# A change to a kernel

A Trainium2 kernel in raw Bass. Each change is traced through the code before it is run; then its result is given, and at the end why.

## The inputs

The reference program's inputs, by name, type and shape:

~~~text
x: float32 [2, 512, 512]
ctx_1024: float32 [2, 1024, 256]
mask_BxS2_bf1: bool [2, 1024]
L0_attn_W_in: float32 [512, 512]
L0_attn_W_out: float32 [512, 512]
L0_attn_log_A: float32 [32, 16]
L0_attn_W_dt: float32 [32, 512]
L0_attn_b_dt: float32 [32]
L0_xattn_Wq: float32 [512, 2048]
L0_xattn_Wk: float32 [256, 1024]
L0_xattn_Wv: float32 [256, 1024]
L0_xattn_Wo: float32 [2048, 512]
L0_ffn_norm1_w: float32 [512]
L0_ffn_norm2_w: float32 [512]
L0_ffn_wq: float32 [512, 2048]
L0_ffn_wk: float32 [512, 512]
L0_ffn_wv: float32 [512, 512]
L0_ffn_wo: float32 [2048, 512]
L0_ffn_gate_w: float32 [512, 8]
L0_ffn_w1: float32 [8, 512, 1024]
L0_ffn_w3: float32 [8, 512, 1024]
L0_ffn_w2: float32 [8, 1024, 512]
~~~

## The kernel

This version passes the check below. Parts that the changes do not touch are left out, as marked.

~~~python
from contextlib import ExitStack
import concourse.bass as bass
import numpy as np
from concourse import mybir
F32 = mybir.dt.float32
F16 = mybir.dt.float16
U8 = mybir.dt.uint8
U32 = mybir.dt.uint32
I32 = mybir.dt.int32
ALU = mybir.AluOpType
ACT = mybir.ActivationFunctionType
AX_X = mybir.AxisListType.X
P = 128
B, S, D = 2, 512, 512
T = B * S
NT = T // P
TPB = S // P
DC = D // P
S2, DCTX = 1024, 256
HD = 128
# ... lines 21 to 24 left out
E, F = 8, 1024
# ... lines 26 to 28 left out
PAIRS = ((0, 0), (0, 1), (1, 0))
# ... lines 30 to 40 left out
        held.append(nc.alloc_semaphore(name=name))
# ... lines 42 to 45 left out
def split_banks(nc, sem, jobs, bank, ident, name):
# ... lines 47 to 49 left out
        wait, blocks, _, _ = jobs[n]
# ... lines 51 to 53 left out
        for src, off, rows, cols in blocks:
            last = nc.tensor.transpose(bank[n % nb][0:cols, off:off + rows], src, ident[0:rows, 0:rows])
        last.then_inc(tr_done, 1)
    def act_job(act, n):
        _, _, hi, _ = jobs[n]
        act.wait_ge(tr_done, n + 1)
        nc.scalar.copy(hi[0], hi[1](bank[n % nb])).then_inc(hi_done, 1)
    def dve_job(dve, n):
        _, _, hi, lo = jobs[n]
# ... lines 63 to 65 left out
def phase_ssm(nc, X, XT, CT, x, ctxt, mask, W_in, W_out, log_A, W_dt, b_dt, consts, rope_in, weights, fetch, spare, wide, first):
    identF, causal, maskb, flag, ropeC, ropeS, zeros = consts
    WPraw, WP, wp_arrived = weights
    with ExitStack() as st:
        sem = phase_semaphores(nc, st)
        def sb(name, shape, dt):
            return st.enter_context(nc.sbuf_tensor(name, shape, dt))
        def pb(name, shape):
            return st.enter_context(nc.psum_tensor(name, shape, F32))
# ... lines 75 to 107 left out
        bank = [pb(f"bank{i}", [P, 512]) for i in range(8)]
# ... lines 109 to 130 left out
        half_done, stats_done, mv_done, ve_done, rstd_done, shift_done, ln_done = (
            sem("half_done"), sem("stats_done"), sem("mv_done"), sem("ve_done"), sem("rstd_done"),
            sem("shift_done"), sem("ln_done"))
# ... lines 134 to 139 left out
        jobs = []
# ... lines 141 to 185 left out
        def _(pool):
# ... lines 187 to 208 left out
            def row_scale(i):
                pool.wait_ge(mv_done, i + 1)
                nc.gpsimd.tensor_scalar(ve[:, i:i + 1], mv[:, i, 1:2], EPS, 1.0, ALU.add, ALU.mult).then_inc(ve_done, 1)
                pool.wait_ge(ve_done, i + 1)
                nc.gpsimd.tensor_tensor(rstd[:, i:i + 1], ve[:, i:i + 1], half[:], ALU.pow).then_inc(rstd_done, 1)
                pool.wait_ge(rstd_done, i + 1)
                nc.gpsimd.tensor_scalar(shift[:, i:i + 1], mv[:, i, 0:1], rstd[:, i:i + 1], -1.0, ALU.mult,
                                        ALU.mult).then_inc(shift_done, 1)
# ... lines 217 to 238 left out
        def _(pe):
# ... lines 240 to 277 left out
            def output(i):
                if i % TPB == 0:
                    pe.wait_ge(ys_lo, DC * (i // TPB + 1))
                    pe.wait_ge(dec_done, 2 * DC)
                if i >= 4:
                    pe.wait_ge(y_added, i - 3)
                for q, (hy, hw) in enumerate(PAIRS):
                    for k in range(DC):
                        last = nc.tensor.matmul(OUTB[i % 4][:, :], YST[:, hy, k, i * P:(i + 1) * P],
                                                woutT[:, hw, k, :], start=(q + k == 0), stop=(q == 2 and k == DC - 1))
                last.then_inc(y_ready, 1)
# ... lines 289 to 392 left out
        def _(dve):
# ... lines 394 to 438 left out
            nc.vector.tensor_tensor(WZ[:, 1], as_dt(bank[3]), WZ[:, 0], ALU.subtract).then_inc(wz_lo, 1)
# ... lines 440 to 470 left out
def phase_norm(nc, name, X, identF, XT=None, norm_w=None, layer=True, out=None, keep=None,
               rows=None, fetch=(), landed=()):
    with ExitStack() as st:
        sem = phase_semaphores(nc, st)
        def sb(n, shape, dt):
            return st.enter_context(nc.sbuf_tensor(f"{name}_{n}", shape, dt))
# ... lines 477 to 482 left out
        ms = sb("ms", [P, NT], F32)
        me = sb("me", [P, NT], F32)
        rr = sb("rr", [P, NT], F32)
        wb = sb("wb", [P, D], F32)
        XR = 4 if rows is None else NT
        xw = sb("xw", [P, 4, D], F32) if rows is None else rows
        bank = [st.enter_context(nc.psum_tensor(f"{name}_bank{i}", [P, 512], F32)) for i in range(4)]
# ... lines 490 to 492 left out
        kept = s("kept")
        ms_done, me_done, rr_done, xw_done, out_done = (
            s("ms_done"), s("me_done"), s("rr_done"), s("xw_done"), s("out_done"))
        rms = norm_w is not None
        jobs = []
# ... lines 498 to 504 left out
        tr_pe, tr_act, tr_dve, tr_lo = split_banks(nc, sem, jobs, bank, identF, name)
        block = st.enter_context(nc.Block())
        @block.sync
        def _(sp):
            if rms:
                sp.dma_start(wb[:], norm_w.partition_broadcast(P)).then_inc(w_in, 16)
                sp.wait_ge(w_in, 16)
            for dst, src, arrived in fetch:
                sp.dma_start(dst, src).then_inc(arrived, 16)
            for arrived, count in landed:
                sp.wait_ge(arrived, count)
            if keep is not None:
                for i in range(NT):
                    sp.wait_ge(ln_done, i + 1)
                    sp.dma_start(keep[:, i, :], X[:, i, :]).then_inc(kept, 16)
                sp.wait_ge(kept, 16 * NT)
# ... lines 521 to 526 left out
        def _(pool):
            nc.gpsimd.memset(half[:], -0.5).then_inc(half_done, 1)
            pool.wait_ge(half_done, 1)
            for i in range(NT + 4):
# ... lines 531 to 536 left out
                if rms and 0 <= n < NT:
                    pool.wait_ge(ms_done, n + 1)
                    nc.gpsimd.tensor_scalar(me[:, n:n + 1], ms[:, n:n + 1], 1.0 / D, EPS, ALU.mult, ALU.add).then_inc(me_done, 1)
                    pool.wait_ge(me_done, n + 1)
                    nc.gpsimd.tensor_tensor(rr[:, n:n + 1], me[:, n:n + 1], half[:], ALU.pow).then_inc(rr_done, 1)
# ... lines 542 to 546 left out
        def _(act):
            if rms:
                for i in range(NT):
                    if layer:
                        act.wait_ge(ln_done, i + 1)
                    if i >= 2:
                        act.wait_ge(ms_done, i - 1)
                    nc.scalar.activation(sq[:, i % 2, :], X[:, i, :], ACT.Square, accum_out=ms[:, i:i + 1]).then_inc(ms_done, 1)
# ... lines 555 to 562 left out
        def _(dve):
            for i in range(NT + 6):
# ... lines 565 to 575 left out
                if rms and 0 <= n < NT:
                    if n == 0:
                        dve.wait_ge(w_in, 16)
                    dve.wait_ge(rr_done, n + 1)
# ... lines 580 to 583 left out
                    nc.vector.scalar_tensor_tensor(out=xw[:, n % XR, :], in0=X[:, n, :], scalar=rr[:, n:n + 1], in1=wb[:],
                                                   op0=ALU.mult, op1=ALU.mult).then_inc(xw_done, 1)
# ... lines 586 to 588 left out
def attention_weights(nc, st, name, groups, KC, Wq, Wk, Wv):
# ... lines 590 to 592 left out
    arrived = nc.alloc_semaphore(name=f"{name}_first_in")
# ... lines 594 to 602 left out
def attention(nc, name, X, XT, KVT, identF, weights, Wq, Wk, Wv, Wo, kv_heads, groups, keys, mask_of, flag, rope, ready=False, tail=None,
              clear=(), wo_raw=None, turned=None, route=None):
    NS = groups * TPB
    NBLK = keys // P
    NB = -(-NBLK // 4)
    KC = KVT.shape[2]
    WQ, WKV = DC * groups * HD, KC * HD
    causal = rope is not None
    JP, JO = 6, TPB
    JT = JP + JO
    NJ = 3
    BANK = ((0, 1, 2, 0, 1, 2, 0, 2, 1, 0), (2, 1, 0, 2, 1, 0, 2, 0, 1, 2))
# ... lines 615 to 617 left out
    NSC, SUM_LAG, LOW_LAG = (4, 1, 2) if causal else (2, 0, 1)
    TAIL = 6 if causal else 4
    LAG = 1 if causal else 0
    if causal:
        proj = [("q", g) for g in range(groups)] + [("k", 0), ("v", 0)]
        slots = {0: ([("proj", 0)], []), 1: ([("proj", 1)], []), 2: ([("proj", 2)], []), 4: ([("proj", 3)], []),
                 5: ([("proj", 4)], []), 6: ([("proj", 5)], []), 9: ([("wo", 0)], []), 11: ([("wo", 1)], []),
                 13: ([("wo", 2)], []), 14: ([("wo", 3)], [])}
    else:
        proj = [("q", 0), ("q", 1), ("k", 0), ("k", 1), ("v", 0), ("v", 1)]
# ... lines 628 to 633 stand in the diff
    def jobs_before(h):
        return JP if isinstance(h, int) and h == 0 else 2 * JP + JT * (h - 1)
    def jobs_back(h, k, last):
        if isinstance(h, int) and h == 1 and k < 2:
            return k + 1
        return 3 if last else (3, 3, 3, 3, 3, 3, 3, 2, 4, 3)[k]
    def projections_before(h):
        return jobs_before(h) if isinstance(h, int) and h <= 1 else jobs_before(h) - JO
# ... lines 642 to 648 stand in the diff
                    if jj == j and late in (None, place):
                        out.append((kind, i, jobs_before(h) + k, k))
                    k += 1
        return out
    with ExitStack() as st:
        sem = phase_semaphores(nc, st)
        def sb(n, shape, dt):
            return st.enter_context(nc.sbuf_tensor(f"{name}_{n}", shape, dt))
        def pb(n, shape):
            return st.enter_context(nc.psum_tensor(f"{name}_{n}", shape, F32))
# ... lines 659 to 665 left out
        SC = [sb(f"SC{i}", [P, keys], F32) for i in range(NSC)]
# ... lines 667 to 676 left out
        rA = [sb(f"rA{i}", [P, S if causal else 1], F32) for i in range(3)]
        rB = [sb(f"rB{i}", [P, S if causal else 1], F32) for i in range(3)]
        psS = [pb(f"psS{i}", [P, NB * 512]) for i in range(NSC)]
        psO = pb("psO", [P, 512])
        psJ = [pb(f"psJ{i}", [P, 512]) for i in range(NJ)]
# ... lines 682 to 686 left out
        wo_in, wo_hi, wo_done = s("wo_in"), s("wo_hi"), s("wo_done")
        scores_ready, masked, exp_done, recip_done, norm_done = (
            s("scores_ready"), s("masked"), s("exp_done"), s("recip_done"), s("norm_done"))
        scale_done, split_done = s("scale_done"), s("split_done")
        landed = [s(f"landed{t}") for t in range(TPB)]
        pv_ready, o_hi, o_lo = s("pv_ready"), s("o_hi"), s("o_lo")
# ... lines 693 to 699 stand in the diff
            xw = [SC[i][:, k * D:(k + 1) * D] for i in range(2) for k in range(2)]
# ... lines 701 to 708 stand in the diff
            as4 = lambda ap: ap[:, :].rearrange("p (k t) -> p k t", k=DC)
            norm_jobs = [((xw_done, i + 1), [(xw[i % 4][:, k * P:(k + 1) * P], k * P, P, P) for k in range(DC)],
                          (XT[:, 0, :, i * P:(i + 1) * P], as4), (XT[:, 1, :, i * P:(i + 1) * P], as4)) for i in range(NT)]
            norm_pe, norm_act, norm_dve, norm_lo = split_banks(nc, sem, norm_jobs, wide_bank, identF, f"{name}_norm")
            next_pieces = [(WN[:, :, c:c + 512], WNraw[:, c:c + 512]) for c in range(0, WN.shape[2], 512)]
            last_h = 2 * kv_heads - 1
# ... lines 715 to 732 stand in the diff
        pool_passed, dve_passed, sp_passed = s("pool_passed"), s("dve_passed"), s("sp_passed")
        wp_pieces = [(WP[:, :, c:c + 512], WPraw[:, c:c + 512]) for c in range(0, WQ + 2 * WKV, 512)]
        wo_pieces = [(WO[:, :, g, :], WOraw[:, g, :]) for g in range(groups)]
        NWP, NWO = len(wp_pieces), len(wo_pieces)
        WP0 = 0 if ready else NWP
        def step_pieces(kv, b, j, last_kv):
# ... lines 739 to 761 left out
        def _(sp):
# ... lines 763 to 766 left out
            def load_wo(kv):
                wait_from(sp, wo_done, kv * NWO)
                sp.dma_start(WOraw, Wo[bass.ds(kv * (groups * HD), groups * HD), :].rearrange(
                    "(g p) d -> p g d", p=P)).then_inc(wo_in, 16)
            def half(h, kv, b, first, last):
                for j in range(NS):
# ... lines 773 to 776 left out
                    sp.wait_ge(split_done, n + 1)
# ... lines 778 to 782 left out
                    if b == 0 and j == 0:
                        if not first:
                            load_wo(kv)
                        if not (isinstance(kv, int) and kv == kv_heads - 1):
                            load_wp(kv)
                        elif tail is not None:
                            sp.dma_start(wb[:], norm_w.partition_broadcast(P)).then_inc(wb_in, 16)
                            for dst, src, arrived in next_loads:
                                sp.dma_start(dst, src).then_inc(arrived, 16)
# ... lines 792 to 804 stand in the diff
            mid = halves(half)
            lo, hi = next(mid)
            with sp.Fori(lo, hi) as kv:
                for b in range(B):
                    half(kv * 2 + b, kv, b, False, False)
            for _ in mid:
                pass
            if tail is not None:
                for t in range(TPB):
                    sp.wait_ge(landed[t], 16 * 2 * kv_heads * groups)
# ... lines 815 to 822 stand in the diff
                    sp.dma_start_transpose(out=XT[:, :, :, i * P:(i + 1) * P].rearrange("p l k t -> p (l k) t"),
                                           in_=XP[:, i].rearrange("p l d -> p (l d)")).then_inc(xt_in[i], 16)
                sp.wait_ge(zeroed, all_zeroed)
        @block.gpsimd
        def _(pool):
            def piece_low(what, i, n):
                (dst, src), hi_done, done = ((wp_pieces[i], wp_hi, wp_done) if what == "wp" else
                                             (wo_pieces[i], wo_hi, wo_done))
                pool.wait_ge(hi_done, n + 1)
                nc.gpsimd.tensor_tensor(dst[:, 1], src, dst[:, 0], ALU.subtract).then_inc(done, 1)
            def rope_sum(h, b, i, job):
                par = i % 3
                pool.wait_ge(job_free, job + 1)
                nc.gpsimd.tensor_tensor(rA[par][:], rA[par][:], rB[par][:], ALU.add).then_inc(rope_added, 1)
            def rope_low(h, b, i):
# ... lines 838 to 841 left out
                nc.gpsimd.tensor_tensor(dst[:, 1, :], rA[par][:], dst[:, 0, :], ALU.subtract).then_inc(rope_done, 1)
            def half(h, kv, b, first, last):
                for j in range(NS):
# ... lines 845 to 850 left out
                    wait_from(pool, split_done, n - 3)
# ... lines 852 to 858 left out
                    if last and tail is not None and 0 <= j - NWO < len(next_pieces):
                        dst, src = next_pieces[j - NWO]
                        pool.wait_ge(next_hi, j - NWO + 1)
                        nc.gpsimd.tensor_tensor(dst[:, 1], src, dst[:, 0], ALU.subtract).then_inc(next_lo, 1)
# ... lines 863 to 870 left out
            lo, hi = next(mid)
# ... lines 872 to 876 left out
            if tail is not None:
                nc.gpsimd.memset(half_power[:], -0.5).then_inc(half_done, 1)
                pool.wait_ge(half_done, 1)
                def both_scales(n, a, e):
                    pool.wait_ge(mv_done, e)
                    nc.gpsimd.tensor_scalar(me[:, a:e], mv[:, a:e, 1], 1.0 + EPS, EPS * EPS, ALU.mult,
                                            ALU.add).then_inc(me_done, 1)
                    pool.wait_ge(me_done, n + 1)
                    nc.gpsimd.tensor_tensor(rr[:, a:e], me[:, a:e], half_power[:, 0:e - a], ALU.pow).then_inc(rr_done, 1)
                def own_scale(n, a, e):
                    nc.gpsimd.tensor_scalar(ve[:, a:e], mv[:, a:e, 1], EPS, 1.0, ALU.add, ALU.mult).then_inc(ve_done, 1)
                    nc.gpsimd.tensor_scalar(negm[:, a:e], mv[:, a:e, 0], -1.0, 1.0, ALU.mult, ALU.mult).then_inc(negm_done, 1)
# ... lines 889 to 891 left out
                    pool.wait_ge(negm_done, n + 1)
                    nc.gpsimd.tensor_tensor(shift[:, a:e], negm[:, a:e], rstd[:, a:e], ALU.mult).then_inc(shift_done, 1)
# ... lines 894 to 901 left out
                pool.wait_ge(next_lo, len(next_pieces))
            if route is not None:
                pool.wait_ge(gw_in, 16)
                nc.gpsimd.tensor_copy(GWP[:, 0], GW[:]).then_inc(gw_hi, 1)
                nc.gpsimd.memset(half_power[:], -0.5).then_inc(half_done, 1)
                pool.wait_ge(gw_hi, 1)
                nc.gpsimd.tensor_tensor(GWP[:, 1], GW[:], GWP[:, 0], ALU.subtract).then_inc(gw_done, 1)
                pool.wait_ge(half_done, 1)
                def row_scale(n, a, e):
                    pool.wait_ge(ms_done, e)
# ... lines 912 to 920 stand in the diff
                kind, a = proj[i]
                wait_from(pe, job_free, job - back + 1)
                if kind == "q":
                    for q, (hw, hx) in enumerate(PAIRS):
                        for k in range(DC):
                            last = nc.tensor.matmul(bank[:, :], wq_v[:, hw, k, a, :], XT[:, hx, k, b * S:(b + 1) * S],
                                                    start=(q + k == 0), stop=(q == 2 and k == DC - 1))
                elif kind == "k":
                    for q, (hw, hx) in enumerate(PAIRS):
                        for k in range(KC):
                            last = nc.tensor.matmul(bank[:, :], wk_v[:, hw, k, :],
                                                    KVT[:, hx, k, b * keys + a * 512:b * keys + a * 512 + 512],
                                                    start=(q + k == 0), stop=(q == 2 and k == KC - 1))
                else:
                    for m in range(4):
                        at = b * keys + (4 * a + m) * P
                        for q, (hw, hx) in enumerate(PAIRS):
                            for k in range(KC):
                                last = nc.tensor.matmul(bank[:, m * P:(m + 1) * P], KVT[:, hx, k, at:at + P],
# ... lines 940 to 953 stand in the diff
                        last = nc.tensor.matmul(acc[t][:, :], OT[1][:, ho, g, t * P:(t + 1) * P], WO[:, hw, g, :],
                                                start=(g + q == 0), stop=(g == groups - 1 and q == 2))
                if gs[-1] == groups - 1:
                    last.then_inc(job_ready, 1)
            early = list(range(groups - 2 if causal else groups - 1))
            def first_parts():
                h = 2 * kv_heads - 1
                pe.wait_ge(wo_done, kv_heads * NWO)
                pe.wait_ge(o_lo, h * groups + len(early))
                pe.wait_ge(masked, (h + 1) * NS)
                for t in range(TPB):
                    if t:
                        pe.wait_ge(job_free, jobs_before(h) + t + 1)
# ... lines 967 to 976 left out
            def values(head, b, g):
                for t in range(TPB):
                    pe.wait_ge(landed[t], 16 * (head + 1))
                wait_from(pe, o_lo, head)
                for blk in range(NBLK):
                    c = blk * P if causal else 0
                    for q, (hv, hp) in enumerate(PAIRS):
                        last = nc.tensor.matmul(psO[:, c:], V[b][:, hv, blk, :], PT[g % NPT][:, blk, hp, c:],
                                                start=(blk + q == 0), stop=(blk == NBLK - 1 and q == 2))
                last.then_inc(pv_ready, 1)
            def jobs(h, kv, b, j, first, last, late):
                for kind, i, job, k in slot_jobs(h, j, first, last, late):
                    if kind == "proj":
                        if b == 1 and i == 0:
                            pe.wait_ge(wp_done, (kv + 1) * NWP + WP0)
# ... lines 992 to 998 stand in the diff
                    if j == 0:
                        pe.wait_ge(job_free, projections_before(h))
                        if causal:
                            pe.wait_ge(rope_done, (h + 1) * (JP - 1))
# ... lines 1003 to 1008 stand in the diff
                    jobs(h, kv, b, j, first, last, 1)
                    if last and j == NS + TAIL - 1 - TPB:
                        first_parts()
            wait_from(pe, wp_done, 0 if ready else WQ // 512)
            for i in range(JP):
                if i == min(i for i, (kind, _) in enumerate(proj) if kind != "q"):
# ... lines 1015 to 1017 left out
            lo, hi = next(mid)
# ... lines 1019 to 1023 left out
            o_all = 2 * kv_heads * groups
            if causal:
                pe.wait_ge(o_lo, o_all - 1)
                last_output(0, [groups - 2])
                last_output(1, [groups - 2])
                pe.wait_ge(o_lo, o_all)
                last_output(0, [groups - 1])
                for t in range(1, TPB):
                    if t + 1 < TPB:
# ... lines 1033 to 1047 stand in the diff
                pe.wait_ge(o_lo, o_all)
                last_output(0, [groups - 1])
                norm_pe(pe, 3)
                for t in range(1, TPB):
                    last_output(t, [groups - 1])
                for i in range(TPB, NT):
                    norm_pe(pe, i)
# ... lines 1055 to 1066 left out
        def _(act):
            def job_high(h, b, i, job, bank):
                act.wait_ge(job_ready, job + 1)
                nc.scalar.copy(job_view(i)(b, 0), bank[:, :]).then_inc(job_hi, 1)
            def rope_high(h, b, i):
# ... lines 1072 to 1075 left out
                nc.scalar.copy(dst[:, 0, :], rA[par][:]).then_inc(rope_hi, 1)
            short = [] if causal else [j for j, l in slots.items() if l[0][0][0] == "proj" and proj[l[0][0][1]][0] != "q"]
            def split_high(h, m, first):
# ... lines 1079 to 1081 left out
                if m >= NPN or not first:
                    act.wait_ge(landed[j % TPB], 16 * (h * groups + (m - NPN) // TPB + 1))
# ... lines 1084 to 1088 left out
            def jobs(h, b, j, first, last, late):
# ... lines 1090 to 1092 left out
            def half(h, kv, b, first, last):
                for j in range(NS + (TAIL if last else 0)):
# ... lines 1095 to 1099 left out
                    if j < NS:
                        w = width(j % TPB)
                        act.wait_ge(masked, n + 1)
                        nc.scalar.activation(SC[j % NSC][:, 0:w], SC[j % NSC][:, 0:w], ACT.Exp,
                                             bias=mn[:, j % 4:j % 4 + 1], scale=-1.0,
                                             accum_out=sm[:, j % 4:j % 4 + 1]).then_inc(exp_done, 1)
# ... lines 1106 to 1114 left out
                    if m % TPB == TPB - 1 and (m >= 0 or not first):
                        mb, mg = (b if m >= 0 else 1 - b), (m % NS) // TPB
                        act.wait_ge(pv_ready, h * groups + m // TPB + 1)
                        nc.scalar.activation(OT[mb][:, 0, mg, :], psO[:, :], ACT.Copy, scale=1.0 / PSCALE).then_inc(o_hi, 1)
                    jobs(h, b, j, first, last, 1)
                    piece = step_pieces(kv, b, j, last or isinstance(kv, int) and kv == kv_heads - 1)
                    if piece and piece[0] == "wp":
                        if piece[1] == 0:
                            act.wait_ge(wp_in, 48 * (kv + 1))
                            act.wait_ge(job_ready, jobs_before(h + 1) - (0 if first else JO))
                        piece_high(*piece[:2])
                    elif piece:
                        if piece[1] == 0:
                            act.wait_ge(wo_in, 16 * (kv + 1))
                            act.wait_ge(job_ready, jobs_before(h))
                        piece_high(*piece[:2])
                    if last and tail is not None and 0 <= j - NWO < len(next_pieces):
                        dst, src = next_pieces[j - NWO]
                        if j == NWO:
                            act.wait_ge(next_in, 16 * len(next_loads))
                        nc.scalar.copy(dst[:, 0], src).then_inc(next_hi, 1)
# ... lines 1136 to 1152 stand in the diff
            def norm_rows(i):
                act.wait_ge(centred, i + 1)
                act.wait_ge(rr_done, rr_after[i])
                nc.scalar.activation(xw[i % 4], xw[i % 4], ACT.Identity, scale=rr[:, i:i + 1]).then_inc(xw_done, 1)
            def norm_x(i):
                act.wait_ge(shift_done, shift_after[i])
                nc.scalar.activation(X[:, i, :], X[:, i, :], ACT.Identity, bias=shift[:, i:i + 1],
# ... lines 1160 to 1170 left out
            lo, hi = next(mid)
# ... lines 1172 to 1203 left out
        def _(dve):
            def job_low(h, b, i, job, bank):
                if plain(i):
                    dve.wait_ge(job_hi, plain_count(h, i))
                    dve.wait_ge(job_ready, job + 1)
# ... lines 1209 to 1213 left out
                dve.wait_ge(job_ready, job + 1)
                if i != 2:
                    wait_from(dve, rope_done, r - 1 if i < 2 else r - 2)
                else:
                    wait_from(dve, rope_done, r - 4)
# ... lines 1219 to 1223 left out
            def output_add(h, b, t, job, bank):
                dve.wait_ge(job_ready, job + 1)
                nc.vector.tensor_tensor(X[:, b * TPB + t, :], bank[:, :], X[:, b * TPB + t, :], ALU.add).then_inc(job_free, 1)
            def jobs(h, b, j, first, last, late):
# ... lines 1228 to 1235 left out
            def split_low(n, j):
# ... lines 1237 to 1240 left out
                nc.vector.scalar_tensor_tensor(out=PN[j % NPN][:, 0:w // P, 1, :], in0=by_block(SC[j % NSC], w),
                                               scalar=rs[:, j % 4:j % 4 + 1], in1=PN[j % NPN][:, 0:w // P, 0, :],
                                               op0=ALU.mult, op1=ALU.subtract).then_inc(split_done, 1)
# ... lines 1244 to 1248 left out
            def norm_centre(i):
                if i == 0:
                    dve.wait_ge(wb_in, 16)
                    dve.wait_ge(split_done, (last_h + 1) * NS)
                    dve.wait_ge(norm_done, (last_h + 1) * NS)
# ... lines 1254 to 1256 left out
                nc.vector.scalar_tensor_tensor(out=xw[i % 4], in0=X[:, i, :], scalar=mv[:, i, 0:1], in1=wb[:],
                                               op0=ALU.subtract, op1=ALU.mult).then_inc(centred, 1)
            def half(h, kv, b, first, last):
                for j in range(NS + (TAIL + VLAG if last else 0)):
                    n = h * NS + j
                    if j < NS:
# ... lines 1263 to 1265 left out
                        wait_from(dve, split_done, n - NSC + 1)
                        stand_apart(dve, dve_passed)
                        nc.vector.tensor_tensor_reduce(out=SC[j % NSC][:, 0:w], in0=psS[j % NSC][:, 0:w],
                                                       in1=mask_of(b, j % TPB), scale=-SCORE_SCALE, scalar=3e38,
                                                       op0=ALU.add, op1=ALU.min,
                                                       accum_out=mn[:, j % 4:j % 4 + 1]).then_inc(masked, 1)
# ... lines 1272 to 1281 left out
                    if m % TPB == TPB - 1 and (m >= 0 or not first):
                        mb, mg = (b if m >= 0 else 1 - b), (m % NS) // TPB
                        dve.wait_ge(o_hi, h * groups + m // TPB + 1)
                        nc.vector.scalar_tensor_tensor(out=OT[mb][:, 1, mg, :], in0=psO[:, :], scalar=1.0 / PSCALE,
                                                       in1=OT[mb][:, 0, mg, :], op0=ALU.mult,
                                                       op1=ALU.subtract).then_inc(o_lo, 1)
                    jobs(h, b, j, first, last, 1)
                    if last and tail is not None and j == NS:
                        for i in range(TPB):
# ... lines 1291 to 1299 stand in the diff
            def row_norm(i):
                dve.wait_ge(rr_done, rr_after[i])
                dve.wait_ge(job_free, last_job(i) + 1)
                nc.vector.scalar_tensor_tensor(out=XW[:, i, :], in0=X[:, i, :], scalar=rr[:, i:i + 1], in1=wb[:],
                                               op0=ALU.mult, op1=ALU.mult).then_inc(xw_done, 1)
# ... lines 1305 to 1326 stand in the diff
            lo, hi = next(mid)
            with dve.Fori(lo, hi) as kv:
                for b in range(B):
                    half(kv * 2 + b, kv, b, False, False)
            for _ in mid:
                pass
            if tail is not None:
                norm_dve(dve, 0)
                norm_dve(dve, 1)
            for t in range(TPB):
                h = 2 * kv_heads - 1
                output_add(h, 1, t, jobs_before(h) + JO + t, acc[t])
                if route is not None and t:
                    if t > 1:
                        row_low(TPB + t - 2)
                    row_norm(TPB + t - 1)
                if tail is not None:
                    norm_stats(TPB + t)
                    if t > 1:
                        norm_dve(dve, t + 2)
                    norm_centre(TPB + t)
                    if t < 2:
                        norm_dve(dve, t + 2)
            if route is not None:
# ... lines 1351 to 1359 stand in the diff
def w13_split_pieces(W13, W13raw):
    return [(W13[:, :, :, k, c:c + F // 2], W13raw[:, :, k, c:c + F // 2]) for c in (0, F // 2) for k in range(DC)]
def phase_route(nc, W13raw, W13, W2raw, w2_load, arrived, lg, top, idx, wts, p12, onehot, rank, row1, first_at, over):
    with ExitStack() as st:
        named = phase_semaphores(nc, st)
        sem = lambda n: named(f"route_{n}")
        def sb(n, shape, dt):
            return st.enter_context(nc.sbuf_tensor(f"route_{n}", shape, dt))
# ... lines 1368 to 1426 left out
        def _(dve):
# ... lines 1428 to 1433 left out
            nc.vector.tensor_tensor(dlt[:], top[:, :, 1], top[:, :, 0], ALU.subtract).then_inc(dlt_done, 1)
# ... lines 1435 to 1460 left out
def phase_moe_routed(nc, X, X2, XT, XW, XPF, XP, XG, YG, identF, w1, w3, w2, W13raw, W13, W2raw, W2, p12, wts, onehot,
                     rank, row1, first_at, arrived, spare, out):
    with ExitStack() as st:
        named = phase_semaphores(nc, st)
        sem = lambda n: named(f"rmoe_{n}")
        def sb(n, shape, dt):
            return st.enter_context(nc.sbuf_tensor(f"rmoe_{n}", shape, dt))
        def pb(n):
            return st.enter_context(nc.psum_tensor(f"rmoe_{n}", [P, 512], F32))
# ... lines 1470 to 1488 left out
        slots = sb("slots", [P, 2, NT], U32)
# ... lines 1490 to 1511 left out
        negm_done, shift_done = sem("negm_done"), sem("shift_done")
# ... lines 1513 to 1573 left out
        def _(pool):
# ... lines 1575 to 1579 left out
            for i in range(NT):
                nc.gpsimd.tensor_tensor(X[:, i, :], X[:, i, :], X2[:, i, :], ALU.add).then_inc(x_added, 1)
# ... lines 1582 to 1586 left out
            for r in range(CTL):
                pool.wait_ge(y_stored[r], 16 * (E - 1))
# ... lines 1589 to 1594 left out
            for i in range(NT):
                pool.wait_ge(mv_done, i + 1)
                nc.gpsimd.tensor_scalar(ve[:, i:i + 1], mv[:, i, 1:2], EPS, 1.0, ALU.add, ALU.mult).then_inc(ve_done, 1)
                nc.gpsimd.tensor_scalar(negm[:, i:i + 1], mv[:, i, 0:1], -1.0, 1.0, ALU.mult, ALU.mult).then_inc(negm_done, 1)
# ... lines 1599 to 1601 left out
                pool.wait_ge(negm_done, i + 1)
                nc.gpsimd.tensor_tensor(shift[:, i:i + 1], negm[:, i:i + 1], rstd[:, i:i + 1], ALU.mult).then_inc(shift_done, 1)
# ... lines 1604 to 1664 left out
        def _(act):
# ... lines 1666 to 1693 left out
            act.wait_ge(arrived[0], 16 * 2 * DC)
# ... lines 1695 to 1698 left out
            for i in range(NT):
                act.wait_ge(shift_done, i + 1)
# ... lines 1701 to 1703 left out
        def _(dve):
# ... lines 1705 to 1778 left out
            nc.vector.tensor_copy(slots[:], slotf[:]).then_inc(slots_done, 1)
# ... lines 1780 to 1789 left out
def phase_moe_dense(nc, X, X2, XT, wts, w1, w3, w2, W13raw, W13, W2raw, W2, scratch,
                    arrived):
    with ExitStack() as st:
        sem = phase_semaphores(nc, st)
        def sb(n, shape, dt):
            return st.enter_context(nc.sbuf_tensor(f"moe_{n}", shape, dt))
        def pb(n, shape):
            return st.enter_context(nc.psum_tensor(f"moe_{n}", shape, F32))
# ... lines 1798 to 1817 left out
        def _(sp):
# ... lines 1819 to 1824 left out
            sp.wait_ge(arrived[0], 16 * 2 * DC)
            sp.wait_ge(arrived[1], 16)
# ... lines 1827 to 1830 left out
        def _(pool):
# ... lines 1832 to 1863 left out
            for i in range(NT):
                nc.gpsimd.tensor_tensor(X[:, i, :], X[:, i, :], X2[:, i, :], ALU.add).then_inc(x_added, 1)
# ... lines 1866 to 1920 left out
def decoder_layer(nc, x, ctxt, mask, W_in, W_out, log_A, W_dt, b_dt, xWq, xWk, xWv, xWo, norm1_w, norm2_w, wq, wk, wv, wo,
                  gate_w, w1, w3, w2, rope_in, XG, YG, out):
    with ExitStack() as st:
        def sb(name, shape, dt):
            return st.enter_context(nc.sbuf_tensor(name, shape, dt))
        X = sb("X", [P, NT, D], F32)
        XT = sb("XT", [P, 2, DC, T], F16)
        identF = sb("identF", [P, P], F32)
        causal = sb("causal", [P, S], F32)
        flag = sb("flag", [P, B], F32)
# ... lines 1931 to 1937 stand in the diff
            at, w = (E - 1) * CAP + r * P, min(P, CAP - r * P)
            cleared.append((YG[at:at + w, :], zeros[0:w, :], zeroed))
        X2 = sb("X2", [P, NT, D], F32)[:]
        wide = sb("wide", [P, 2, NT, D], F32)[:]
        first = sb("first", [P, 2 * DC * F], F32)[:]
        XW, XPF = wide[:, 0], wide[:, 1]
        XP = XPF.rearrange("p t d -> p (t d)").bitcast(F16).rearrange("p (t l d) -> p t l d", l=2, d=D)
        W13raw = first.rearrange("p (i k f) -> p i k f", i=2, k=DC)
        OWN = DC * 4 * HD + 2 * DC * HD
        own_raw = first[:, 0:OWN]
        own_split = first[:, OWN:2 * OWN].bitcast(F16).rearrange("p (l c) -> p l c", l=2)
        own_wo = first[:, 2 * OWN:].rearrange("p (g d) -> p g d", d=D)
        own_in = nc.alloc_semaphore(name="sa_first_in")
        own_loads = [(dst, src, own_in) for dst, src in head_loads(own_raw, DC * 4 * HD, DC * HD, DC, 4, wq, wk, wv, 0)]
        lg = sb("lg", [P, NT, E], F32)
        top = sb("top", [P, NT, 8], F32)
        idx = sb("idx", [P, NT, 8], U32)
        arrived = [nc.alloc_semaphore(name=f"first_{w}_in") for w in ("w13", "w2")]
        next_loads = [(W13raw[:, i, k, :], w[0, k * P:(k + 1) * P, :], arrived[0])
                      for i, w in enumerate((w1, w3)) for k in range(DC)]
        with ExitStack() as cross:
            CT = cross.enter_context(nc.sbuf_tensor("CT", [P, 2, DCTX // P, B * S2], F16))
            maskb = cross.enter_context(nc.sbuf_tensor("maskb", [P, B, S2], F32))
            weights, loads = attention_weights(nc, cross, "xa", 2, DCTX // P, xWq, xWk, xWv)
            phase_ssm(nc, X, XT, CT, x, ctxt, mask, W_in, W_out, log_A, W_dt, b_dt,
# ... lines 1963 to 1973 stand in the diff
        wts = sb("wts", [P, NT, E], F32)
        p12 = sb("p12", [P, 2, NT], F32)
        onehot = sb("onehot", [P, 2, NT, E], F32)
        rank = sb("rank", [P, NT, E], F32)
        row1 = sb("row1", [P, CTL * P], F32)
        first_at = sb("first_at", [P, NT], F32)
        over = sb("over", [P, 1], I32)
        phase_route(nc, W13raw, W13, W2raw, (W2raw[:], w2[0].rearrange("(k p) d -> p k d", p=P), arrived[1]), arrived, lg,
# ... lines 1982 to 2016 left out
~~~

## The check

Each version is built for the chip and then run in the instruction-level simulator with its race detector on. The run must end, and the outputs must be finite and agree with the reference within bounds. A version can fail by a data race, a semaphore race, a deadlock, NaN or inf, wrong values, a read of memory that it has not written, or a refusal by the build. The simulator fills memory that was never written with NaN and refuses most reads of bytes that still belong to an earlier tile.

## Change 1, to the kernel above

~~~diff
--- before.py
+++ after.py
@@ -628,6 +628,8 @@
         slots = {0: ([("proj", 0)], []), 1: ([("proj", 1)], []), 2: ([("proj", 2)], []),
                  3: ([("proj", 3)], [("proj", 4)]), 4: ([("proj", 5)], []), 5: ([("wo", 0)], []),
                  6: ([("wo", 1)], []), 7: ([("wo", 2)], [("wo", 3)])}
+    late_slots = {7: ([("wo", 0)], []), 8: ([("wo", 1)], []), 9: ([("wo", 2)], []), 11: ([("wo", 3)], [])}
+    parts_at = {3: 0, 4: 1, 5: 2}
     assert len(proj) == JP and (not LAG or NS - 1 not in slots)
     last_proj_slot = max(j for j, l in slots.items() if any(k == "proj" for k, _ in l[0] + l[1]))
     first_piece = last_proj_slot + 1
@@ -642,7 +644,7 @@
     def slot_jobs(h, j, first, last, late=None):
         out, k = [], 0
         for jj in range(NS):
-            for place, jobs in enumerate(slots.get(jj, ([], []))):
+            for place, jobs in enumerate((late_slots if causal and last else slots).get(jj, ([], []))):
                 for kind, i in jobs:
                     if kind == "wo" and first or kind == "proj" and last:
                         continue
@@ -693,7 +695,7 @@
         job_ready, job_hi, job_free = s("job_ready"), s("job_hi"), s("job_free")
         rope_added, rope_hi, rope_done = s("rope_added"), s("rope_hi"), s("rope_done")
         if tail is not None:
-            norm_w, keep, (WNraw, WN, next_in), next_loads, wb = tail
+            norm_w, keep, (WNraw, WN, next_in), next_loads, wb, kept = tail
             stats, mv = sb("stats", [P, NT, 6], F32), sb("mv", [P, NT, 2], F32)
             half_power = sb("half_power", [P, TPB], F32)
             ve, rstd, negm, shift, me, rr = (sb(n, [P, NT], F32) for n in ("ve", "rstd", "negm", "shift", "me", "rr"))
@@ -701,8 +703,8 @@
             wide_bank = [psS[i][:, k * 512:(k + 1) * 512] for i in range(2) for k in range(2)][0:3]
             half_done, wb_in, stats_done, mv_done, ve_done, rstd_done, ln_done = (
                 s("half_done"), s("wb_in"), s("stats_done"), s("mv_done"), s("ve_done"), s("rstd_done"), s("ln_done"))
-            negm_done, shift_done, me_done, rr_done, centred, xw_done, kept, next_hi, next_lo = (
-                s("negm_done"), s("shift_done"), s("me_done"), s("rr_done"), s("centred"), s("xw_done"), s("kept"),
+            negm_done, shift_done, me_done, rr_done, centred, xw_done, next_hi, next_lo = (
+                s("negm_done"), s("shift_done"), s("me_done"), s("rr_done"), s("centred"), s("xw_done"),
                 s("next_hi"), s("next_lo"))
             rr_after = (1, 1, 1, 1, 2, 3, 4, 5)
             shift_after = (1, 1, 1, 1, 2, 2, 3, 3)
@@ -715,18 +717,19 @@
             def last_job(i):
                 return jobs_before(last_h) + (i if i < TPB else JO + i - TPB)
         if route is not None:
-            norm_w, XW, XP, gate_w, lg, top, idx, next_loads, zeroed, all_zeroed = route
+            norm_w, XW, XP, gate_w, lg, top, idx, next_loads, zeroed, all_zeroed, kept = route
             wb, GW, GWP = sb("wb", [P, D], F32), sb("GW", [P, DC, E], F32), sb("GWP", [P, 2, DC, E], F16)
             half_power = sb("half_power", [P, TPB], F32)
             ms, me, rr = (sb(n, [P, NT], F32) for n in ("ms", "me", "rr"))
-            psL = psS[0:B]
             wb_in, gw_in, gw_hi, gw_done, half_done = (
                 s("wb_in"), s("gw_in"), s("gw_hi"), s("gw_done"), s("half_done"))
             ms_done, me_done, rr_done, xw_done, xp_hi, xp_lo = (
                 s("ms_done"), s("me_done"), s("rr_done"), s("xw_done"), s("xp_hi"), s("xp_lo"))
             xt_in = [s(f"xt_in{i}") for i in range(NT)]
             logits_ready, lg_done, top_done, idx_done = s("logits_ready"), s("lg_done"), s("top_done"), s("idx_done")
-            rr_after = (1, 1, 1, 1, 2, 3, 4, 5)
+            rr_after = range(1, NT + 1)
+            square_at = (10, 11, 12, 14)
+            choice = [(0, 4, psS[0]), (4, 6, psS[1]), (6, 7, psS[2]), (7, 8, psO)]
             last_h = 2 * kv_heads - 1
             def last_job(i):
                 return jobs_before(last_h) + (i if i < TPB else JO + i - TPB)
@@ -792,13 +795,6 @@
                         elif route is not None:
                             sp.dma_start(wb[:], norm_w.partition_broadcast(P)).then_inc(wb_in, 16)
                             sp.dma_start(GW[:], gate_w.rearrange("(k p) e -> p k e", p=P)).then_inc(gw_in, 16)
-                    if last and route is not None and 0 <= j - first_load < len(next_loads):
-                        if j == first_load:
-                            sp.wait_ge(wo_done, kv_heads * NWO)
-                            sp.wait_ge(job_ready, jobs_before(h))
-                        dst, src, arrived = next_loads[j - first_load]
-                        sp.dma_start(dst, src).then_inc(arrived, 16)
-            first_load = NWO + 1
             load_wo(0)
             for dst, src, arrived in clear:
                 sp.dma_start(dst, src).then_inc(arrived, 16)
@@ -815,8 +811,11 @@
                 for i in range(NT):
                     sp.wait_ge(ln_done, i + 1)
                     sp.dma_start(keep[:, i, :], X[:, i, :]).then_inc(kept, 16)
-                sp.wait_ge(kept, 16 * NT)
             if route is not None:
+                sp.wait_ge(wo_done, kv_heads * NWO)
+                sp.wait_ge(job_ready, jobs_before(last_h))
+                for dst, src, arrived in next_loads:
+                    sp.dma_start(dst, src).then_inc(arrived, 16)
                 for i in range(NT):
                     sp.wait_ge(xp_lo, i + 1)
                     stand_apart(sp, sp_passed)
@@ -912,9 +911,8 @@
                     nc.gpsimd.tensor_scalar(me[:, a:e], ms[:, a:e], 1.0 / D, EPS, ALU.mult, ALU.add).then_inc(me_done, 1)
                     pool.wait_ge(me_done, n + 1)
                     nc.gpsimd.tensor_tensor(rr[:, a:e], me[:, a:e], half_power[:, 0:e - a], ALU.pow).then_inc(rr_done, 1)
-                row_scale(0, 0, TPB)
-                for i in range(TPB, NT):
-                    row_scale(i - TPB + 1, i, i + 1)
+                for i in range(NT):
+                    row_scale(i, i, i + 1)
         @block.tensor
         def _(pe):
             def project(h, b, i, job, bank, back=NJ):
@@ -940,14 +938,15 @@
                                                         wv_v[:, hw, k, :], start=(q + k == 0),
                                                         stop=(q == 2 and k == KC - 1))
                 last.then_inc(job_ready, 1)
-            def output(h, b, t, job, bank, back=NJ):
-                pe.wait_ge(o_lo, (h + 1) * groups)
+            def output(h, b, t, job, bank, back=NJ, gs=range(groups)):
+                pe.wait_ge(o_lo, h * groups + gs[-1] + 1)
                 wait_from(pe, job_free, job - back + 1)
-                for g in range(groups):
+                for g in gs:
                     for q, (ho, hw) in enumerate(PAIRS):
                         last = nc.tensor.matmul(bank[:, :], OT[b][:, ho, g, t * P:(t + 1) * P], WO[:, hw, g, :],
                                                 start=(g + q == 0), stop=(g == groups - 1 and q == 2))
-                last.then_inc(job_ready, 1)
+                if gs[-1] == groups - 1:
+                    last.then_inc(job_ready, 1)
             def last_output(t, gs):
                 for g in gs:
                     for q, (ho, hw) in enumerate(PAIRS):
@@ -992,7 +991,8 @@
                         project(h + 1, 1 - b, i, job, psJ[BANK[b][k]], jobs_back(h, k, last))
                     else:
                         pe.wait_ge(wo_done, (kv + b) * NWO)
-                        output(h - 1, 1 - b, i, job, psJ[BANK[b][k]], jobs_back(h, k, last))
+                        output(h - 1, 1 - b, i, job, psJ[BANK[b][k]], jobs_back(h, k, last),
+                               range(groups - 1, groups) if causal and last and i in parts_at.values() else range(groups))
             def half(h, kv, b, first, last):
                 for j in range(NS + (TAIL if last else 0)):
                     n = h * NS + j
@@ -1003,6 +1003,11 @@
                     if j < NS:
                         scores(n, b, j // TPB, j % TPB, j)
                     jobs(h, kv, b, j, first, last, 0)
+                    if causal and last and j in parts_at:
+                        k = parts_at[j]
+                        pe.wait_ge(wo_done, kv_heads * NWO - NWO)
+                        output(h - 1, 1 - b, k, jobs_before(h) + k, psJ[BANK[b][k]], jobs_back(h, k, last),
+                               range(groups - 1))
                     m = j - TAIL
                     if m % TPB == TPB - 1 and (m >= 0 or not first):
                         values(head_of(h, m), b if m >= 0 else 1 - b, (m % NS) // TPB)
@@ -1033,15 +1038,15 @@
                         last_output(t + 1, [groups - 2])
                     last_output(t, [groups - 1])
                 pe.wait_ge(gw_done, 1)
-                for i in range(NT):
-                    pe.wait_ge(xt_in[i], 16)
-                    for q, (hx, hw) in enumerate(PAIRS):
-                        for k in range(DC):
-                            logits = nc.tensor.matmul(psL[i // TPB][:, i % TPB * E:(i % TPB + 1) * E], XT[:, hx, k, i * P:(i + 1) * P],
-                                                      GWP[:, hw, k, :], start=(q + k == 0),
-                                                      stop=(q == 2 and k == DC - 1))
-                    if i % TPB == TPB - 1:
-                        logits.then_inc(logits_ready, 1)
+                for lo, hi, bank in choice:
+                    for i in range(lo, hi):
+                        pe.wait_ge(xt_in[i], 16)
+                        for q, (hx, hw) in enumerate(PAIRS):
+                            for k in range(DC):
+                                logits = nc.tensor.matmul(bank[:, (i - lo) * E:(i - lo + 1) * E],
+                                                          XT[:, hx, k, i * P:(i + 1) * P], GWP[:, hw, k, :],
+                                                          start=(q + k == 0), stop=(q == 2 and k == DC - 1))
+                    logits.then_inc(logits_ready, 1)
             else:
                 for i in range(3):
                     norm_pe(pe, i)
@@ -1136,17 +1141,18 @@
                     if last and tail is not None and j == NS:
                         for i in range(TPB):
                             norm_rows(i)
+                    if last and route is not None and j in square_at:
+                        row_square(square_at.index(j))
                     if last and route is not None and j == NS + 2:
-                        act.wait_ge(split_done, (last_h + 1) * NS)
-                        for i in range(TPB):
-                            row_square(i)
                         for i in range(TPB):
                             row_high(i)
             def row_square(i):
                 act.wait_ge(job_free, last_job(i) + 1)
-                if i >= 4:
-                    act.wait_ge(ms_done, i - 3)
-                nc.scalar.activation(SC[i % 4][:, 0:D], X[:, i, :], ACT.Square, accum_out=ms[:, i:i + 1]).then_inc(ms_done, 1)
+                if i == 0:
+                    act.wait_ge(rope_done, 2 * kv_heads * (JP - 1))
+                if i >= 3:
+                    act.wait_ge(ms_done, i - 2)
+                nc.scalar.activation(rA[i % 3][:], X[:, i, :], ACT.Square, accum_out=ms[:, i:i + 1]).then_inc(ms_done, 1)
             def row_high(i):
                 act.wait_ge(xw_done, i + 1)
                 nc.scalar.copy(XP[:, i, 0, :], XW[:, i, :]).then_inc(xp_hi, 1)
@@ -1291,9 +1297,11 @@
                             norm_stats(i)
                         for i in range(TPB):
                             norm_centre(i)
+                    if last and route is not None and j == NS:
+                        dve.wait_ge(wb_in, 16)
+                        row_norm(0)
                     if last and route is not None and j == NS + 2:
-                        dve.wait_ge(wb_in, 16)
-                        for i in range(TPB):
+                        for i in range(1, TPB):
                             row_norm(i)
                         for i in range(TPB):
                             row_low(i)
@@ -1305,22 +1313,23 @@
             def row_low(i):
                 dve.wait_ge(xp_hi, i + 1)
                 nc.vector.tensor_tensor(XP[:, i, 1, :], XW[:, i, :], XP[:, i, 0, :], ALU.subtract).then_inc(xp_lo, 1)
-            def best_two(b):
-                tiles = range(b * TPB, (b + 1) * TPB)
-                dve.wait_ge(logits_ready, b + 1)
-                nc.vector.tensor_copy(lg[:, b * TPB:(b + 1) * TPB, :].rearrange("p t e -> p (t e)"),
-                                      psL[b][:, 0:TPB * E]).then_inc(lg_done, 1)
-                dve.wait_ge(lg_done, b + 1)
-                for i in tiles:
+            def best_two(n):
+                lo, hi, bank = choice[n]
+                dve.wait_ge(logits_ready, n + 1)
+                nc.vector.tensor_copy(lg[:, lo:hi, :].rearrange("p t e -> p (t e)"), bank[:, 0:(hi - lo) * E]).then_inc(lg_done, 1)
+                dve.wait_ge(lg_done, n + 1)
+                for i in range(lo, hi):
                     last = nc.vector.max(top[:, i, :], lg[:, i, :])
                 last.then_inc(top_done, 1)
-                dve.wait_ge(top_done, b + 1)
-                for i in tiles:
+                dve.wait_ge(top_done, n + 1)
+                for i in range(lo, hi):
                     last = nc.vector.max_index(idx[:, i, :], top[:, i, :], lg[:, i, :])
                 last.then_inc(idx_done, 1)
             for i, (dst, src) in enumerate(wp_pieces if not ready else []):
                 dve.wait_ge(wp_hi, i + 1)
                 nc.vector.tensor_tensor(dst[:, 1], src, dst[:, 0], ALU.subtract).then_inc(wp_done, 1)
+            if route is not None:
+                dve.wait_ge(kept, 16 * NT)
             for i in range(JP):
                 job_low(0, 0, i, i, ring[i % len(ring)])
             mid = halves(half)
@@ -1351,9 +1360,9 @@
                 row_low(6)
                 row_norm(7)
                 row_low(7)
-                best_two(0)
-                best_two(1)
-                dve.wait_ge(idx_done, B)
+                for n in range(len(choice)):
+                    best_two(n)
+                dve.wait_ge(idx_done, len(choice))
             if tail is not None:
                 norm_dve(dve, 6)
                 norm_dve(dve, 7)
@@ -1931,7 +1940,7 @@
         ropeC = sb("ropeC", [P, S], F32)
         ropeS = sb("ropeS", [P, S], F32)
         zeros = sb("zeros", [P, D], F32)
-        zeroed = nc.alloc_semaphore(name="zeroed")
+        zeroed, kept = nc.alloc_semaphore(name="zeroed"), nc.alloc_semaphore(name="kept")
         xg = XG.rearrange("(n p r) d -> n p r d", p=P, r=2)
         cleared = [(xg[i], zeros[:].unsqueeze(1).broadcast_to([P, 2, D]), zeroed) for i in range(E * CAP // (2 * P))]
         for r in range(CTL):
@@ -1963,11 +1972,11 @@
                       (identF, causal, maskb, flag, ropeC, ropeS, zeros), rope_in, weights, loads, X2, wide, first)
             attention(nc, "xa", X, XT, CT, identF, weights, xWq, xWk, xWv, xWo, 8, 2, S2,
                       lambda b, t: maskb[:, b, :], flag, None, ready=True, turned=wide,
-                      tail=(norm1_w, X2, (own_raw, own_split, own_in), own_loads, own_wo[:, 0, :]))
+                      tail=(norm1_w, X2, (own_raw, own_split, own_in), own_loads, own_wo[:, 0, :], kept))
         attention(nc, "sa", X, XT, XT, identF, (own_raw, own_split, own_in), wq, wk, wv, wo, 4, 4, S,
                   lambda b, t: causal[:, S - (t + 1) * P:S], None, (ropeC, ropeS), ready=True, clear=cleared, wo_raw=own_wo,
                   turned=wide[:, :, TPB:, :],
-                  route=(norm2_w, XW, XP, gate_w, lg, top, idx, next_loads, zeroed, 16 * len(cleared)))
+                  route=(norm2_w, XW, XP, gate_w, lg, top, idx, next_loads, zeroed, 16 * len(cleared), kept))
         W13 = sb("W13", [P, 2, 2, DC, F], F16)
         W2raw = sb("W2raw", [P, FC, D], F32)
         W2 = sb("W2", [P, 2, FC, D], F16)
~~~

### Trace

1. The hunks, in order.
- `late_slots` (7, 8, 9, 11) and `parts_at` {3:0, 4:1, 5:2} are added, and `slot_jobs` uses `late_slots` in the last causal half.
- `kept` becomes a kernel-level semaphore, passed through `tail` and `route`.
- `psL` goes. `rr_after` becomes 1..8. `square_at` and `choice` (psS[0], psS[1], psS[2], psO) arrive.
- SP issues `next_loads` after its loop, and `sp.wait_ge(kept, ...)` is removed.
- Pool runs `row_scale` per tile.
- `output` takes `gs`, and `half` on PE issues partial outputs at j = 3, 4, 5.
- The logits and `best_two` follow `choice`.
- ACT squares into `rA` at j = 10, 11, 12, 14. DVE does `row_norm(0)` at NS and waits on `kept`.

2. `kept`. Does X get overwritten while SP's DMA still reads it? The eight DMAs each add 16, and the next phase has `dve.wait_ge(kept, 16 * NT)` = 128 before its loop. X is written there by `output_add`, on DVE, behind that wait. X2 is read much later. The wait asks for the full total, so partial completions cannot meet it; the Trainium skill on DMA says only the full count means the data has landed. Closed.

3. `next_loads`. Destination W13raw is `first`, which also holds the own weights and `own_wo`. SP still waits `wo_done` at 4*4 = 16 and `job_ready` at `jobs_before(last_h)` before the first load. These are the same two guards the removed block had, now later in program order. Closed.

4. `row_scale(i, i, i + 1)`: for i = 0 it waits ms_done 1, then me_done 1, and raises rr_done to 1; for i = 7 it waits ms_done 8 and reaches rr_done 8. `row_norm(i)` waits `rr_after[i]` = i+1. The counts agree. The operands are SBUF slices on Pool, `half_power[:, 0:1]` among them, memset before `half_done`.

5. `row_square` writes `rA[i % 3]`, [P, 512] in the causal case, equal to D. Can rope work still hold rA? At i = 0 ACT waits `rope_done` 2*4*5 = 40, all rope results. Reuse at i = 3 waits ms_done 1. Tile i waits `job_free` for its own output. Output jobs are issued by PE at j = 7, 8, 9, 11, before ACT's squares at 10, 11, 12, 14. No printed line makes a cycle.

6. `choice`. Logit columns start at 0 in each bank, at most 4*8 = 32. psS[0] takes tiles 0..3, as psL[0] did. psS[1] takes tiles 4..5, psS[2] tile 6, psO tile 7. If the unseen `acc[0]` lies in psS[2], tile 6 waits `xt_in[6]`, which follows DVE's `row_norm(6)`, and that follows `output_add` of t = 0. psO's last reader is the o_lo instruction, and PE waits `o_lo` at `o_all`. Each group starts with its own `start`, and one group finishes its tile before the next opens. `best_two` counts 1..4 against four increments. Closed.

7. Partial outputs, banks. Last half: h = 7, b = 1, so k = 0, 1, 2 use psJ[2], psJ[1], psJ[0] from `BANK[1]`. The preceding half (b = 0) ended with k = 7, 8, 9 on banks 2, 1, 0. `job_free >= job - 2` for k = 0 covers that k = 7 job; the next two follow likewise. Output k = 3 goes to bank 2, behind the release of k = 0. The remainder with g = 3 has `start` false and adds onto bits set in its own bank. Only the remainder increments `job_ready`, so counts hold. Closed.

8. Partial outputs, the OT operand. With h-1 = 6, `gs = range(3)` waits o_lo >= 6*4+3 = 27, and the remainder 28. PE issues `values` at m = -5 (j = 1) and m = -1 (j = 5), the third and fourth heads of half 6. The part at j = 3 follows the third. Closed.

9. Partial outputs, the WO operand. The new lines are `pe.wait_ge(wo_done, kv_heads * NWO - NWO)`, that is 16 - 4 = 12, then matmuls reading `WO[:, hw, g, :]` for g = 0, 1, 2. Which kv does that WO have to hold? Half 6 belongs to kv = 6 // 2 = 3. The regular job for the same output, in `jobs`, waits `(kv + b) * NWO` = (3 + 1)*4 = 16. So 12 is one whole set short: it says kv = 0, 1, 2 have been split, not kv = 3.

10. Does the gap matter, or is set 3 already split by then? In half 6 the outputs of half 5 need WO of kv = 2, with wait (3 + 0)*4 = 12, and they occupy slots 9 to 14. WO is one buffer (`wo_pieces` always names `WO[:, :, g, :]`), so set 3 can be written only after those outputs. ACT's guard for the first piece is `act.wait_ge(job_ready, jobs_before(h))`, which covers those outputs when h = 7 and not when h = 6. The old `first_load = NWO + 1` with its wait for 16 in the last half fits pieces at the opening steps of half 7. `step_pieces` is left out, so the exact step is not printed, but the buffer reuse puts the split in half 7.

11. So in half 7 ACT copies `WO[:, 0, g]` (piece_high) and Pool writes `WO[:, 1, g]` through `piece_low`, raising `wo_done` from 12 to 16. PE's wait for 12 was already met in half 6, when the regular jobs waited 12. Is there another edge from those writes to PE at j = 3? `o_lo` 27 comes from DVE after ACT's `o_hi`; it does not follow Pool's later `wo_done` increments. The `job_free` wait concerns jobs of half 6. The score bank waits trail by four steps. None of these names the low-half writes of pieces 0..2.

12. Running it: PE at j = 3 reads both planes of g = 0..2 for k = 0, at j = 4 and 5 for k = 1 and 2. ACT and Pool write those planes in the same half, and the first semaphore that orders the writes before a PE read is the wait for 16 at j = 7, after all three partial sums. Depending on timing a partial sum would use stale kv = 2 weights. The memory is written before, so no NaN follows.

13. Weighing. Kept, loads, scales, rA, logits banks and OT close by printed waits. The WO read stands unordered against the ACT and Pool writes of the same bytes on every schedule, since the wait count is one set too low. Wrong values could follow from it, but the race detector would meet the unordered access first. The forecast is a data race on WO in SBUF; the remaining doubt is the unseen `step_pieces`.

Verdict before the run: it fails with a data race (chance of passing: 7 in 100).

### Result

The version failed with a data race.

~~~text
RaceCondition: Single-core race (core 0)
READ(sa_WO) without proper synchronization with prior op WRITE(sa_WO) which is Pool instruction #475, but this READ is only synchronized with Pool instructions through #474.
Prior Instruction I-5828 :  PL TensorTensor wait:S[sa_wo_hi]>=13 out=[dt.float16@sa_WO_set+2048:[[4096, 128], [1, 512]]] in=[dt.float32@first_set+6144:[[8192, 128], [1, 512]], dt.float16@sa_WO_set:[[4096, 128], [1, 512]]] op=AluOpType.subtract  update:S[sa_wo_done]++1
Current Instruction I-7709 :  PE Matmult out=[dt.float32@sa_psJ2_set:[[512, 128], [1, 512]]] in=[dt.float16@sa_WO_set+2048:[[4096, 128], [1, 512]], dt.float16@sa_OT0_set:[[4096, 128], [1, 128]]] start_tensor_calc=False stop_tensor_calc=False tile_size=(128, 128) tile_position=(0, 0) 
~~~

## Trying a fix

Step 9 found this WO wait short. The prior op, Pool #475 waiting `sa_wo_hi` 13, writes the low plane of set 3's piece 0, the thirteenth `wo_done` count. The current PE matmul reads it into `psJ2` at 12. Pieces 0 to 2 need 12 + 3 = 15.

~~~diff
--- before.py
+++ after.py
@@ -1006,5 +1006,5 @@
                     if causal and last and j in parts_at:
                         k = parts_at[j]
-                        pe.wait_ge(wo_done, kv_heads * NWO - NWO)
+                        pe.wait_ge(wo_done, kv_heads * NWO - 1)
                         output(h - 1, 1 - b, k, jobs_before(h) + k, psJ[BANK[b][k]], jobs_back(h, k, last),
                                range(groups - 1))
~~~

Count 15 covers both planes of g = 0, 1, 2, since Pool waits for ACT's high half before each low half; the remainder keeps its wait for 16. The new risk is a deadlock: `step_pieces` is not printed, and piece 2 must be split without scores later than j = 3. Splits likely open half 7, so this should hold, and asking only for 15 leaves piece 3 a later step. A second hidden fault is possible. Chance of passing: 90 in 100.

The patched version passed the check.

The run confirms that 15 orders the early reads behind pieces 0 to 2 in the simulator; the patched version was not run on a chip. The patch cures the fault: all three parts stay at j = 3, 4, 5, and piece 3 keeps the remainder's wait for 16. It gives up no part of the change. The forecast's opening of half 7 for the splits was a guess at `step_pieces`; the pass shows no deadlock.

## Why change 1 failed

A wait for a reloaded single buffer has to count the writes of the set that the reader uses, unless another wait already orders them before the read. The wait for 12 was already required in half 6, so it added no order against the fourth set. Before the change, the only reader of this set for half 6's outputs was the regular job, behind `(kv + b) * NWO` = 16.

A chip could be harmed: the Trainium skill's architecture page says engines run in parallel and meet only at semaphores, so PE could take old or half-replaced weights.

The trace in hindsight. Step 9 decided it by setting 12 against the regular job's 16, and step 10 tied the fourth set to half 7. The recounts hold: `o_lo` 27 and 28, `rope_done` 40, banks 2, 1, 0, `values` at j = 1 and 5.

Step 12, which lets no semaphore before j = 7 order either engine's writes, and step 13 overreach, the latter with "unordered against the ACT and Pool writes": the message shows only Pool's low-plane write. The g = 0 high-plane read comes just before the named matmul and was not reported, so a missing order against ACT is not shown.

Step 10 rested on `step_pieces`, which is left out; the message settles that such a write meets the early read. Step 6 guessed at the unseen `acc`. The patched version keeps the `choice`, `kept` and `rA` changes as they were, so those closures stand in the simulator.

To carry over. When work that reads a reloaded single buffer is moved earlier with its own wait, compare that wait's count with the count the original reader used for the same set, work out how many pieces the early part reads, and ask whether an earlier wait already satisfied it.
